# Output path of the final residual: early write of x, accumulating DMA of the normalised result, and an earlier start for the first two groups

A Trainium2 kernel in raw Bass, reviewed for correctness before it was run.

## The reference

~~~python
import numpy as np
import jax
import jax.numpy as jnp
def _softmax(x, axis=-1):
    return jax.nn.softmax(x, axis=axis)
def _gelu(x):
    return jax.nn.gelu(x, approximate=True)
def _silu(x):
    return jax.nn.silu(x)
def _sigmoid(x):
    return jax.nn.sigmoid(x)
def _layernorm(x, axis=-1, eps=1e-05):
    m = jnp.mean(x, axis=axis, keepdims=True)
    v = jnp.var(x, axis=axis, keepdims=True)
    return (x - m) / jnp.sqrt(v + eps)
def _scatter_add(tgt, idx, src, axis=0):
    return tgt.at[idx].add(src)
def _segment_sum(src, seg, n):
    return jax.ops.segment_sum(src, seg, n)
kernel_name = 'mk_sandwich_d1_jaxref_r8_a56e11'
def setup_inputs(seed: int=0):
    np.random.seed(seed)
    _w = jnp.asarray
    def _L0_attn_setup():
        import jax, jax.numpy as jnp
        import numpy as np
        DIM = 128
        BATCH = 4
        SEQ = 512
        key = jax.random.key(seed)
        ks = jax.random.split(key, 5)
        s = 1.0 / np.sqrt(DIM)
        x = jax.random.normal(ks[0], (BATCH, SEQ, DIM), dtype=jnp.float32)
        W_in = jax.random.uniform(ks[1], (DIM, DIM), jnp.float32, -s, s)
        b_in = jax.random.uniform(ks[2], (DIM,), jnp.float32, -s, s)
        W_out = jax.random.uniform(ks[3], (DIM, DIM), jnp.float32, -s, s)
        b_out = jax.random.uniform(ks[4], (DIM,), jnp.float32, -s, s)
        decay = jnp.float32(0.25)
        mix = jnp.float32(0.5)
        return {'x': x, 'W_in': W_in, 'b_in': b_in, 'W_out': W_out, 'b_out': b_out, 'decay': decay, 'mix': mix}
    _L0_attn_in = _L0_attn_setup()
    def _L0_ffn_setup():
        import jax, jax.numpy as jnp
        import numpy as np
        E = 8
        TOPK = 2
        D = 128
        F = 512
        B, S = (2, 64)
        def _gmm(x, W, expert_onehot):
            return jnp.einsum('te,td,edf->tf', expert_onehot, x, W)
        key = jax.random.key(seed)
        k1, k2, k3, k4, k5 = jax.random.split(key, 5)
        scale_d = 1.0 / np.sqrt(D)
        scale_f = 1.0 / np.sqrt(F)
        return {'inputs': jax.random.normal(k1, (B, S, D), jnp.float32), 'gate_kernel': jax.random.normal(k2, (D, E), jnp.float32) * scale_d, 'w0': jax.random.normal(k3, (E, D, F), jnp.float32) * scale_d, 'w1': jax.random.normal(k4, (E, D, F), jnp.float32) * scale_d, 'wo': jax.random.normal(k5, (E, F, D), jnp.float32) * scale_f}
    _L0_ffn_in = _L0_ffn_setup()
    _d = {'L0_attn_x': _L0_attn_in['x'], 'L0_attn_W_in': _L0_attn_in['W_in'], 'L0_attn_b_in': _L0_attn_in['b_in'], 'L0_attn_W_out': _L0_attn_in['W_out'], 'L0_attn_b_out': _L0_attn_in['b_out'], 'L0_attn_decay': _L0_attn_in['decay'], 'L0_attn_mix': _L0_attn_in['mix'], 'L0_ffn_gate_kernel': _L0_ffn_in['gate_kernel'], 'L0_ffn_w0': _L0_ffn_in['w0'], 'L0_ffn_w1': _L0_ffn_in['w1'], 'L0_ffn_wo': _L0_ffn_in['wo']}
    _x0 = _d['L0_attn_x']
    _d['L0_attn_x'] = jax.random.normal(jax.random.fold_in(jax.random.key(seed), 1), (8, 512, 128), dtype=_x0.dtype)
    del _x0
    return _d
def reference(L0_attn_x, L0_attn_W_in, L0_attn_b_in, L0_attn_W_out, L0_attn_b_out, L0_attn_decay, L0_attn_mix, L0_ffn_gate_kernel, L0_ffn_w0, L0_ffn_w1, L0_ffn_wo):
    def _L0_attn_ref(x, W_in, b_in, W_out, b_out, decay, mix):
        import jax, jax.numpy as jnp
        import numpy as np
        DIM = 128
        BATCH = 4
        SEQ = 512
        shifted = jnp.pad(x, ((0, 0), (1, 0), (0, 0)))[:, :-1]
        inp = mix * x + (1.0 - mix) * shifted
        h = jax.nn.relu(jnp.einsum('bsd,ed->bse', inp, W_in) + b_in)
        def step(state, h_t):
            state = state * decay + h_t
            return (state, state)
        h_t_major = jnp.swapaxes(h, 0, 1)
        _, states = jax.lax.scan(step, jnp.zeros((x.shape[0], x.shape[2]), x.dtype), h_t_major)
        states = jnp.swapaxes(states, 0, 1)
        return jnp.einsum('bsd,ed->bse', states, W_out) + b_out
    def _L0_ffn_ref(inputs, gate_kernel, w0, w1, wo):
        import jax, jax.numpy as jnp
        import numpy as np
        E = 8
        TOPK = 2
        D = 128
        F = 512
        B, S = (2, 64)
        def _gmm(x, W, expert_onehot):
            return jnp.einsum('te,td,edf->tf', expert_onehot, x, W)
        dtype = inputs.dtype
        gate_logits = jnp.einsum('bsd,de->bse', inputs, gate_kernel)
        weights, selected_experts = jax.lax.top_k(gate_logits, TOPK)
        weights = jax.nn.softmax(weights.astype(jnp.float32), axis=-1).astype(dtype)
        inputs_2d = jnp.reshape(inputs, (-1, D))
        flat_sel = jnp.ravel(selected_experts)
        sort_idx = jnp.argsort(flat_sel)
        rep = jnp.repeat(inputs_2d, TOPK, axis=0)
        sorted_hidden = jnp.take(rep, sort_idx, axis=0)
        T = flat_sel.shape[0]
        group_sizes = jnp.zeros((E,), jnp.int32).at[flat_sel].add(1)
        expert_ids = jnp.repeat(jnp.arange(E), group_sizes, total_repeat_length=T)
        onehot = jax.nn.one_hot(expert_ids, E, dtype=dtype)
        layer_1 = _gmm(sorted_hidden, w0, onehot)
        layer_2 = _gmm(sorted_hidden, w1, onehot)
        intermediate = jax.nn.silu(layer_1) * layer_2
        layer_3 = _gmm(intermediate, wo, onehot)
        unsort = jnp.take(layer_3, jnp.argsort(sort_idx), axis=0)
        combined = unsort * jnp.ravel(weights)[:, None]
        out = jnp.sum(combined.reshape(-1, TOPK, D), axis=1)
        return out.reshape(inputs.shape).astype(dtype)
    x = L0_attn_x
    x = x + _layernorm(_L0_attn_ref(_layernorm(x, axis=-1), L0_attn_W_in, L0_attn_b_in, L0_attn_W_out, L0_attn_b_out, L0_attn_decay, L0_attn_mix), axis=-1)
    x = x + _layernorm(_L0_ffn_ref(_layernorm(x, axis=-1), L0_ffn_gate_kernel, L0_ffn_w0, L0_ffn_w1, L0_ffn_wo), axis=-1)
    return x
_drawn_inputs = setup_inputs
def setup_inputs(seed=0):
    import zlib
    import numpy as np
    out = dict(_drawn_inputs(seed))
    spreads = {}
    factors = {}
    for name, (base, spread) in spreads.items():
        noise = np.random.default_rng([zlib.crc32(name.encode()), seed]).standard_normal(out[name].shape)
        drawn = base * np.exp(spread * noise) if base else spread * noise
        out[name] = jnp.asarray(drawn.astype(out[name].dtype))
    for name, factor in factors.items():
        out[name] = (out[name] * factor).astype(out[name].dtype)
    return out
~~~

## The kernel before

This version passed the check below.

Parts that the change does not touch are left out, as marked.

~~~python
from contextlib import ExitStack
import concourse.bass as bass
from concourse import mybir
F32 = mybir.dt.float32
F32R = mybir.dt.float32r
BF16 = mybir.dt.bfloat16
I32 = mybir.dt.int32
U32 = mybir.dt.uint32
ALU = mybir.AluOpType
ACT = mybir.ActivationFunctionType
AX = mybir.AxisListType
P = 128
B, S, D = 8, 512, 128
E, F, K = 8, 512, 2
T = B * S
G = S // P
FC = F // P
EPS = 1e-5
REGION = T + P
ROW = D + 2
TILES = T * K // P + E - 1
SPARE = TILES - T * K // P
NO_PAIR = 2 * K * T
WCOLS = E * F
W_CHUNKS = WCOLS // D
BIAS_ROWS = 96
STEP = 8
PHASES = B - 1
FULL_TILES = STEP * (PHASES - 1)
LAST_TILES = TILES - FULL_TILES
OLD_TILES = FULL_TILES + STEP + E - 1
ROUNDS = range(-4, PHASES - 1)
RING = 16
Y_SLOTS = 4
PAIRS = 4
ROOT1, ROOT2, ROOT3 = 5, 4, 3
W_SPLITS = 8
GROUPS = ((0, 1), (1, 3), (3, 5), (5, 7), (7, 8))
def sandwich_kernel(nc, x_in, w_in_in, b_in_in, w_out_in, b_out_in, decay_in, mix_in,
                    gate_in, w0_in, w1_in, wo_in, out):
    ctx = ExitStack()
    with ctx:
        def sb(name, shape, dt=F32):
            return ctx.enter_context(nc.sbuf_tensor("sb_" + name, shape, dt))
        def sem(name):
            return ctx.enter_context(nc.semaphore(name))
        def pair(name, shape, dt=F32):
            return [sb(f"{name}{n}", shape, dt) for n in range(2)]
        expert_rows = nc.dram_tensor("expert_rows", [E * REGION + SPARE * P, ROW], F32)
        pair_rows = nc.dram_tensor("pair_rows", [T * K, D], F32)
# ... lines 51 to 83 left out
        pad_row = sb("pad_row", [P, ROW])
        stats1, stats2, stats3 = (pair(f"stats{n}_", [P, G, 6]) for n in (1, 2, 3))
        mv1, mv2, mv3 = (pair(f"mv{n}_", [P, G, 2]) for n in (1, 2, 3))
        sd1, sd2, sd3 = (pair(f"sd{n}_", [P, G]) for n in (1, 2, 3))
        rs1, rs2, rs3 = (pair(f"rs{n}_", [P, G]) for n in (1, 2, 3))
        nm1, nm3 = (pair(f"nm{n}_", [P, G]) for n in (1, 3))
        nm2 = sb("nm2", [P, B * G])
        early = sb("early", [P, 6 * S])
# ... lines 92 to 131 left out
        y_pair = pair("y_pair", [P, PAIRS], I32)
        x_hi, x_lo = pair("x_hi", [P, P], F32R), pair("x_lo", [P, P], F32R)
        gatedT = pair("gatedT", [P, F])
        silu = [w_raw[:, n * F:(n + 1) * F] for n in (0, 1)]
        gated = [w_raw[:, n * F:(n + 1) * F] for n in (2, 3)]
        pair_cols = G * K * D
        pairs_in = [w_raw[:, 4 * F + n * pair_cols:4 * F + (n + 1) * pair_cols] for n in range(5)]
        pairs_in += [early[:, n * pair_cols:(n + 1) * pair_cols] for n in range(2)]
        pairs_in += [w_raw[:, 4 * F + 5 * pair_cols:4 * F + 6 * pair_cols]]
        def pairs_of(first, end):
            if first in (5, 6):
                return early[:, (first - 5) * pair_cols:(end - 5) * pair_cols]
            at = 4 * F + min(first, 5) * pair_cols
            return w_raw[:, at:at + (end - first) * pair_cols]
        def pair_tile(n, k):
            at = (n % G * K + k) * D
            return pairs_in[n // G][:, at:at + D]
        stats4 = sb("stats4", [P, B * G, 6])
        mv4 = sb("mv4", [P, B * G, 2])
        scaled_var, sd4, inv4, rs4, nm4 = (sb(n, [P, B * G]) for n in (
            "scaled_var", "sd4", "inv4", "rs4", "nm4"))
        bank = [ctx.enter_context(nc.psum_tensor(f"bank{n}", [P, 512], F32)) for n in range(8)]
        p_xeT, p_l1, p_l2, p_gatedT = bank[:4]
        p_y = bank[4:6]
        p_wT = bank[5]
        def p_first(b):
            return bank[4] if b in (1, 3) else bank[6]
        def p_second(b):
            return bank[5] if b == 1 else bank[7]
        def before_in(bank_of, b):
            return max([n for n in range(b) if bank_of(n) is bank_of(b)], default=-1)
        s_x = [sem(f"x_in{n}") for n in range(5)]
        s_small, s_bias_in = sem("small_in"), sem("bias_in")
        s_w_in = [sem("w0_in"), sem("w1_in"), sem("wo_in")]
        s_w_hi, s_w0_lo, s_w1_lo = sem("w_hi"), sem("w0_lo"), sem("w1_lo")
        s_pool_const, s_pool_step, s_const = sem("pool_const"), sem("pool_step"), sem("const")
        s_wT_ps, s_wT = sem("wT_ps"), sem("wT")
        s_apart = sem("waited_apart")
        names_a = ("stats1 mv1 sd1 rs1 xn1 xn1T_ps shifted mixed hidden_ps hidden states attn_ps "
                   "nm1 nm3 stats2 mv2 sd2 rs2 x1 nm2 stats3 mv3 sd3 rs3 xn2 "
                   "xn2T_ps xn2T gate_ps gap top8 choice choice_f onehot taken total "
                   "rank_ps rank place4 place count late1 late2 late3 late_rs1 late_rs2 late_rs3")
        a = {n: sem("a_" + n) for n in names_a.split()}
        s_sent = [sem("rows_sent_even"), sem("rows_sent_odd")]
        s_spare, s_pads = sem("spare_rows"), sem("pads")
        s_b, s_table = sem("table_step"), sem("table")
        names_c = "xeT_ps x_hi x_lo l1_ps l2_ps silu gated gatedT_ps gatedT y_ps y not_first y_pair"
        c = {n: sem("c_" + n) for n in names_c.split()}
        s_rows_in = [sem(f"tile_in{n}") for n in range(RING)]
        s_y_sent = [sem(f"y_sent{n}") for n in range(Y_SLOTS)]
        names_d = "out_end m stats mv scaled sd inv rs nm normed out x1"
        d = {n: sem("d_" + n) for n in names_d.split()}
        s_exp, s_weight = sem("exp"), sem("weight")
        s_pairs_in = [sem(f"pairs_in{n}") for n in range(len(GROUPS))]
        s_out = sem("out_written")
        def wait(eng, s, value):
            if value > 0:
                eng.wait_ge(s, value)
        def wait_apart(eng, s, value):
            eng.wait_ge(s, value).then_inc(s_apart, 1)
        def sent_by(b):
            return 16 * K * G * (b // 2 + 1)
        def tiles_of_phase(p):
            first = STEP * (p - 1)
            return range(first, first + STEP if p < PHASES else TILES)
        def w_split(n):
            size = 2 * W_CHUNKS // W_SPLITS
            return n * size, size
        def subtract_hi(eng, first, size):
            span = slice(first, first + size)
            return eng.tensor_tensor(w_parts[:, span, 1, :], w_raw_chunks[:, span],
                                     w_parts[:, span, 0, :].bitcast(F32), ALU.subtract)
        def x_tile(b, j):
            return x[:, b * G + j, :]
        def sums(n):
            return pair_tile(n, 0)
        def normed_of(first, end):
            return pairs_of(first, end).rearrange("p (n k d) -> p n k d", k=K, d=D)[:, :, 0, :]
        def slots():
            for t in range(STEP * ROUNDS[0], TILES + 5):
                yield t // STEP, t % STEP, t
        def is_tile(t):
            return 0 <= t < TILES
        def is_batch(b):
            return 0 <= b < B
        block = ctx.enter_context(nc.Block())
        @block.sync
        def _(sp):
            tokens = x_in.rearrange("b (j p) d -> p (b j) d", p=P)
            def load_x(n, first, end):
                sp.dma_start(x[:, first * G:end * G],
                             tokens[:, first * G:end * G]).then_inc(s_x[n], 16)
            def load_w(n, w):
                sp.dma_start(w_raw[:, n * WCOLS:(n + 1) * WCOLS].rearrange(
                    "p (e f) -> p e f", e=E), w.rearrange("e d f -> d e f")
                             ).then_inc(s_w_in[n], 16)
            load_x(0, 0, 1)
            sp.dma_start(gate[:], gate_in).then_inc(s_small, 16)
            sp.dma_start(b_rows[:], b_out_in.rearrange("(o n) -> o n", o=1).broadcast_to(
                [BIAS_ROWS, D])).then_inc(s_bias_in, 16)
            load_x(1, 1, 2)
            sp.wait_ge(s_small, 16 * 6)
            load_w(0, w0_in)
            load_x(2, 2, 3)
            load_x(3, 3, 4)
            load_w(1, w1_in)
            load_x(4, 4, B)
            sp.dma_start(w_raw[:, 2 * WCOLS:].rearrange("p (e c n) -> p e c n", e=E, c=FC),
                         wo_in.rearrange("e (c p) n -> p e c n", p=P)).then_inc(s_w_in[2], 16)
            def load_tile(t):
                first = sp.value_load(tile_row_i[0:1, t:t + 1], min_val=0,
                                      max_val=E * REGION + (SPARE - 1) * P)
                sp.dma_start(taken_rows[:, t % RING, :],
                             expert_rows[bass.ds(first, P), :]).then_inc(s_rows_in[t % RING], 16)
            for p in range(1, PHASES + 1):
                if p == PHASES:
                    sp.wait_ge(a["count"], B)
                    for e in range(E):
                        first = sp.value_load(pad_start_i[0:1, e:e + 1], min_val=e * REGION,
                                              max_val=e * REGION + T)
                        sp.dma_start(expert_rows[bass.ds(first, P), :],
                                     pad_row[:]).then_inc(s_pads, 16)
                sp.wait_ge(s_table, p)
                sp.wait_ge(s_sent[p % 2], sent_by(p))
                sp.wait_ge(s_sent[1 - p % 2], sent_by(p - 1))
                if p == PHASES:
                    sp.wait_ge(s_pads, 16 * E)
                    sp.wait_ge(s_spare, 16 * SPARE)
                for t in tiles_of_phase(p):
                    wait(sp, c["y_pair"], (t - RING) // PAIRS + 1)
                    load_tile(t)
            def wait_sent(tiles):
                for n in range(Y_SLOTS):
                    sp.wait_ge(s_y_sent[n], 16 * len(range(n, tiles, Y_SLOTS)))
            wait_sent(OLD_TILES)
            pairs = pair_rows[:].rearrange("(b p n) d -> p b (n d)", b=B, p=P)
            for g, (first, end) in enumerate(GROUPS):
                if end == B:
                    wait_sent(TILES)
                sp.dma_start(pairs_of(first, end).rearrange("p (b n) -> p b n", b=end - first),
                             pairs[:, first:end]).then_inc(s_pairs_in[g], 16)
            results = out.rearrange("b (j p) d -> p b j d", p=P)
            for g, (first, end) in enumerate(GROUPS):
                if g < len(GROUPS) - 1:
                    sp.wait_ge(d["out"], g + 1)
                else:
                    sp.wait_ge(d["out_end"], 1)
                sp.dma_start(results[:, first:end],
                             x[:, first * G:end * G].rearrange("p (b j) d -> p b j d", j=G)
                             ).then_inc(s_out, 16)
            sp.wait_ge(s_out, 16 * len(GROUPS))
        @block.gpsimd
        def _(pool):
            pool.memset(ident[:], 0.0)
            pool.memset(before_b[:], 1.0)
            pool.memset(ones_f[:], 1.0)
            pool.memset(ones_b[:], 1.0)
            pool.memset(pad_row[:], 0.0).then_inc(s_pool_step, 1)
            pool.wait_ge(s_pool_step, 1)
            pool.affine_select(out=ident[:], in_=ident[:], compare_op=ALU.not_equal, fill=1.0,
                               base=0, pattern=[[-1, P]], channel_multiplier=1)
            pool.affine_select(out=before_b[:], in_=before_b[:], compare_op=ALU.is_gt, fill=0.0,
                               base=0, pattern=[[1, P]], channel_multiplier=-1)
            pool.memset(pad_row[:, D:D + 1], float(NO_PAIR))
            pool.iota(expert_i[:], pattern=[[1, E]], base=0, channel_multiplier=0)
            pool.iota(token2_i[:].rearrange("p (b j) -> p b j", b=B),
                      pattern=[[K * S, B], [K, G]], base=0, channel_multiplier=K * G)
            pool.iota(tile_i[:], pattern=[[P, LAST_TILES]], base=0,
                      channel_multiplier=0).then_inc(s_pool_const, 1)
            pool.wait_ge(s_pool_const, 1)
            for n in range(SPARE):
                first = E * REGION + n * P
                pool.dma_start(expert_rows[first:first + P, :], pad_row[:]).then_inc(s_spare, 16)
            def late_power(k, late, b, mv, sd, rs):
                pool.wait_ge(a[f"mv{k}"], b + 1)
                pool.tensor_tensor(sd[:], mv[:, :, 1], eps[:].broadcast_to([P, G]),
                                   ALU.add).then_inc(a[f"late{k}"], 1)
                pool.wait_ge(a[f"late{k}"], late + 1)
                pool.tensor_tensor(rs[:], sd[:], minus_half[:].broadcast_to([P, G]),
                                   ALU.pow).then_inc(a[f"late_rs{k}"], 1)
            def send_row(b, n):
                if not is_batch(b):
                    return
                j, k = n // K, n % K
                if n == 0:
                    wait_apart(pool, a["place"], b + 1)
                pool.indirect_dma_start(
                    expert_rows[:, :],
                    bass.IndirectOffsetOnAxis(ap=place[b % 2][:, k, j:j + 1], axis=0),
                    row[b % 2][:, j, :], None).then_inc(s_sent[b % 2], 16)
            def send_y(t):
                if not is_tile(t):
                    return
                slot, group = t % Y_SLOTS, t // PAIRS
                wait_apart(pool, c["y_pair"], group + 1)
                wait_apart(pool, c["y"], t + 1)
                pool.indirect_dma_start(
                    pair_rows[:, :],
                    bass.IndirectOffsetOnAxis(
                        ap=y_pair[group % 2][:, t % PAIRS:t % PAIRS + 1], axis=0),
                    y_rows[slot][:], None, bounds_check=T * K - 1,
                    oob_is_err=False).then_inc(s_y_sent[slot], 16)
            def a_slot(k, s):
                b1, b2, sent = k + 4, k + 3, k + 2
                if k == -4 and s == 4:
                    for n in range(W_SPLITS // 2):
                        pool.wait_ge(s_w_hi, n + 1)
                        first, size = w_split(n)
                        subtract_hi(pool, first, size // 2)
                        subtract_hi(pool, first + size // 2, size // 2).then_inc(s_w0_lo, 1)
                if s == 0:
                    send_row(sent, 0)
                elif s == 1:
                    if is_batch(b2) and b2 >= ROOT3:
                        late_power(3, b2 - ROOT3, b2, mv3[b2 % 2], sd3[b2 % 2], rs3[b2 % 2])
                    send_row(sent, 1)
                elif s == 2:
                    send_row(sent, 2)
                    send_row(sent, 3)
                elif s == 3:
                    send_row(sent, 4)
                    b = b1 + 1
                    if is_batch(b) and b >= ROOT1:
                        late_power(1, b - ROOT1, b, mv1[b % 2], sd1[b % 2], rs1[b % 2])
                elif s == 4:
                    send_row(sent, 5)
                    send_row(sent, 6)
                elif s == 5:
                    send_row(sent, 7)
                elif s == 7:
                    if is_batch(b1) and b1 >= ROOT2:
                        late_power(2, b1 - ROOT2, b1, mv2[b1 % 2], sd2[b1 % 2], rs2[b1 % 2])
            def one_over_sd(g, first, end):
                pool.wait_ge(d["scaled"], g + 1)
                pool.tensor_tensor(
                    sd4[:, first * G:end * G], scaled_var[:, first * G:end * G],
                    eps[:].broadcast_to([P, (end - first) * G]), ALU.add).then_inc(d["sd"], 1)
                pool.wait_ge(d["sd"], g + 1)
                pool.tensor_tensor(
                    inv4[:, first * G:end * G], sd4[:, first * G:end * G],
                    minus_half[:].broadcast_to([P, (end - first) * G]),
                    ALU.pow).then_inc(d["inv"], 1)
            for k, s, t in slots():
                send_y(t - 4)
                a_slot(k, s)
                if t == OLD_TILES + 8:
                    one_over_sd(0, *GROUPS[0])
            for g, (first, end) in enumerate(GROUPS[:-1]):
                one_over_sd(g + 1, *GROUPS[g + 1])
                pool.wait_ge(d["normed"], g + 1)
                pool.tensor_tensor(x[:, first * G:end * G], x[:, first * G:end * G],
                                   normed_of(first, end), ALU.add).then_inc(d["out"], 1)
        @block.scalar
        def _(act):
            for to, of in ((decay, decay_in), (mix, mix_in)):
                act.dma_start(to[:], of.rearrange("(o n) -> o n", o=1).broadcast_to(
                    [P, 1])).then_inc(s_small, 16)
            act.dma_start(w_in[:], w_in_in).then_inc(s_small, 16)
            act.dma_start(w_out[:], w_out_in).then_inc(s_small, 16)
            act.dma_start(b_in[:], b_in_in.rearrange("(p o) -> p o", o=1)).then_inc(s_small, 16)
            act.wait_ge(s_const, 1)
            def root(k, b, mv, sd):
                act.wait_ge(a[f"mv{k}"], b + 1)
                act.activation(sd[b % 2][:], mv[b % 2][:, :, 1], ACT.Sqrt,
                               bias=eps[:]).then_inc(a[f"sd{k}"], 1)
            def normalise1(b, first, end):
                if first == 0:
                    act.wait_ge(a["nm1"], b + 1)
                for j in range(first, end):
                    last = act.activation(xn1[:, j, :], x_tile(b, j), ACT.Identity,
                                          scale=rs1[b % 2][:, j:j + 1],
                                          bias=nm1[b % 2][:, j:j + 1])
                if end == G:
                    last.then_inc(a["xn1"], 1)
            def shift(b):
                if b == 0:
                    act.wait_ge(s_const, 2)
                act.wait_ge(a["xn1T_ps"], b + 1)
                act.activation(shifted[:, 1:S], p_first(b)[:, 0:S - 1], ACT.Copy,
                               scale=one_minus_mix[:]).then_inc(a["shifted"], 1)
            def relu(b):
                act.wait_ge(a["hidden_ps"], b + 1)
                act.activation(hidden, p_first(b)[:], ACT.Relu,
                               bias=b_in[:]).then_inc(a["hidden"], 1)
            def normalise3(b, first, end):
                n = b % 2
                if first == 0:
                    if b >= 2:
                        act.wait_ge(s_sent[n], sent_by(b - 2))
                    act.activation(row[n][:, :, D], token2_f[:, b * G:(b + 1) * G], ACT.Copy)
                    act.wait_ge(a["nm3"], b + 1)
                for j in range(first, end):
                    last = act.activation(row[n][:, j, 0:D], x_tile(b, j), ACT.Identity,
                                          scale=rs3[n][:, j:j + 1], bias=nm3[n][:, j:j + 1])
                if end == G:
                    last.then_inc(a["xn2"], 1)
            def turned(b):
                act.wait_ge(a["xn2T_ps"], b + 1)
                act.activation(xn2T, p_second(b)[:], ACT.Copy).then_inc(a["xn2T"], 1)
            def round_w(n):
                first, size = w_split(n)
                if n % (W_SPLITS // 2) == 0:
# ... lines 434 to 437 left out
            def a_slot(k, s, part):
# ... lines 439 to 448 left out
                elif part == 1:
# ... lines 450 to 453 left out
                    elif s == 6 and is_batch(b1 + 1):
                        normalise1(b1 + 1, 2, 3)
                else:
                    if s == 1 and 0 <= b2 < ROOT3:
                        root(3, b2, mv3, sd3)
                    elif s == 3 and is_batch(b2):
                        normalise3(b2, 1, G if b2 < ROOT3 else 3)
                    elif s == 4 and b1 + 1 < ROOT1:
                        root(1, b1 + 1, mv1, sd1)
# ... lines 463 to 503 left out
            def normalise4(g, first, end):
                act.wait_ge(d["nm"], g + 1)
                for n in range(first * G, end * G):
                    last = act.activation(sums(n), sums(n), ACT.Identity,
                                          scale=rs4[:, n:n + 1], bias=nm4[:, n:n + 1])
                last.then_inc(d["normed"], 1)
            root(1, 0, mv1, sd1)
            normalise1(0, 0, G)
            for k, s, t in slots():
                first_part(t)
                take_y(t - 4)
                if t == OLD_TILES - 4:
                    act.wait_ge(a["gap"], B)
                    act.activation(weight[:, 1, :], logit_gap[:], ACT.Tanh,
                                   scale=0.5).then_inc(s_exp, 1)
                elif t == TILES + 2:
                    normalise4(0, *GROUPS[0])
                a_slot(k, s, 0)
                gate_curve(t - 1)
                a_slot(k, s, 1)
                gated_turned(t - 2)
                a_slot(k, s, 2)
            for g, (first, end) in enumerate(GROUPS):
                if g:
                    normalise4(g, first, end)
        @block.vector
        def _(dve):
# ... lines 531 to 553 left out
            def split_bias():
# ... lines 555 to 570 left out
                last.then_inc(s_const, 1)
            def mean_var(k, b, mv, of):
                wait_apart(dve, a[f"stats{k}"], b + 1)
                for j in range(G):
                    last = dve.bn_aggr(mv[b % 2][:, j, :], of[b % 2][:, j, :])
                last.then_inc(a[f"mv{k}"], 1)
            def inverse(k, b, root_last, sd, rs):
                if b < root_last:
                    dve.wait_ge(a[f"sd{k}"], b + 1)
                    dve.reciprocal(rs[b % 2][:], sd[b % 2][:]).then_inc(a[f"rs{k}"], 1)
                    dve.wait_ge(a[f"rs{k}"], b + 1)
                else:
                    dve.wait_ge(a[f"late_rs{k}"], b - root_last + 1)
            def minus_mean_over_sd(nm, b, mv, rs):
                return dve.scalar_tensor_tensor(out=nm, in0=mv[b % 2][:, :, 0], scalar=-1.0,
                                                in1=rs[b % 2][:], op0=ALU.mult, op1=ALU.mult)
            def sums1(b):
                if b < len(s_x):
                    dve.wait_ge(s_x[b], 16)
                for j in range(G):
# ... lines 591 to 612 left out
            def residual(b):
                inverse(2, b, ROOT2, sd2, rs2)
                for j in range(G):
                    last = dve.scalar_tensor_tensor(
                        out=x_tile(b, j), in0=p_first(b)[:, j * D:(j + 1) * D],
                        scalar=rs2[b % 2][:, j:j + 1], in1=x_tile(b, j), op0=ALU.mult,
                        op1=ALU.add)
                last.then_inc(a["x1"], 1)
                minus_mean_over_sd(nm2[:, b * G:(b + 1) * G], b, mv2, rs2).then_inc(a["nm2"], 1)
            def add_nm2(b):
# ... lines 623 to 625 left out
                dve.tensor_tensor(x[:, b * G:(b + 1) * G], x[:, b * G:(b + 1) * G],
                                  nm2[:, b * G:(b + 1) * G, None].broadcast_to([P, G, D]),
                                  ALU.add).then_inc(d["x1"], 1)
            def sums3(b):
                wait_apart(dve, a["x1"], b + 1)
                for j in range(G):
                    last = dve.bn_stats(stats3[b % 2][:, j, :], x_tile(b, j))
# ... lines 633 to 671 left out
            def put(b):
# ... lines 673 to 684 left out
                dve.tensor_scalar(count_i[n][:], p_second(b)[:, G * E:(G + 1) * E],
                                  float(P - 1 if b == B - 1 else 0), None,
                                  ALU.add).then_inc(a["count"], 1)
                dve.wait_ge(a["rank"], b + 1)
# ... lines 689 to 717 left out
            def experts_past(p):
                n = len(tiles_of_phase(p))
                done["skip"] = signal(dve.scalar_tensor_tensor(
                    out=skip[:], in0=used[:, 1:], scalar=float(REGION), in1=full[:], op0=ALU.add,
# ... lines 722 to 726 left out
            def experts_of_tiles(p):
                n, tiles = len(tiles_of_phase(p)), tiles_of_phase(p)
                dve.wait_ge(s_b, done["past"])
                done["expert"] = signal(dve.tensor_reduce(
# ... lines 731 to 734 left out
            def rows_skipped(p):
                n, tiles = len(tiles_of_phase(p)), tiles_of_phase(p)
                dve.wait_ge(s_b, done["past_skip"])
                done["skipped"] = signal(dve.tensor_reduce(skipped[:, 0:n], past_skip[:, 0:n, 0:E],
# ... lines 739 to 742 left out
            def rows_of_tiles(p):
                n, tiles = len(tiles_of_phase(p)), tiles_of_phase(p)
                dve.wait_ge(s_b, done["skipped"])
                dve.scalar_tensor_tensor(
# ... lines 747 to 825 left out
            def a_slot(k, s, part):
# ... lines 827 to 901 left out
                elif s == 7 and part == 0:
                    if has1:
                        sums2(b1)
                else:
                    if has1:
                        mean_var(2, b1, mv2, stats2)
# ... lines 908 to 934 left out
            def weights():
# ... lines 936 to 944 left out
                dve.wait_ge(s_weight, 3)
                dve.tensor_tensor(weight[:, 1, :], half1[:], denom[:],
                                  ALU.mult).then_inc(s_weight, 1)
                dve.wait_ge(s_weight, 5)
            def sum_pairs(g, first, end):
                dve.wait_ge(s_pairs_in[g], 16)
                for n in range(first * G, end * G):
                    last = dve.scalar_tensor_tensor(
                        out=sums(n), in0=pair_tile(n, 1),
                        scalar=weight[:, 1, n:n + 1], in1=sums(n), op0=ALU.mult, op1=ALU.add)
                last.then_inc(d["m"], 1)
            def stats_of(g, first, end):
                dve.wait_ge(d["m"], g + 1)
                for n in range(first * G, end * G):
                    last = dve.bn_stats(stats4[:, n, :], sums(n))
                last.then_inc(d["stats"], 1)
            def aggregate(g, first, end):
                dve.wait_ge(d["stats"], g + 1)
                for n in range(first * G, end * G):
                    last = dve.bn_aggr(mv4[:, n, :], stats4[:, n, :])
                last.then_inc(d["mv"], 1)
            def scaled(g, first, end):
                dve.wait_ge(d["mv"], g + 1)
                dve.tensor_tensor(scaled_var[:, first * G:end * G], mv4[:, first * G:end * G, 1],
                                  weight0_square[:, first * G:end * G],
                                  ALU.mult).then_inc(d["scaled"], 1)
            def scale(g, first, end):
                dve.wait_ge(d["inv"], g + 1)
                dve.tensor_tensor(rs4[:, first * G:end * G], inv4[:, first * G:end * G],
                                  weight[:, 0, first * G:end * G], ALU.mult).then_inc(d["rs"], 1)
            def offset(g, first, end):
                dve.wait_ge(d["rs"], g + 1)
                dve.scalar_tensor_tensor(out=nm4[:, first * G:end * G],
                                         in0=mv4[:, first * G:end * G, 0], scalar=-1.0,
                                         in1=rs4[:, first * G:end * G], op0=ALU.mult,
                                         op1=ALU.mult).then_inc(d["nm"], 1)
            sums1(0)
            mean_var(1, 0, mv1, stats1)
            offset1(0)
            constants()
            for k, s, t in slots():
                rest_part(t)
                if k in ROUNDS:
                    a_slot(k, s, 0)
                times_gate_curve(t - 1)
                pairs_of_tiles(t)
                if k in ROUNDS:
                    a_slot(k, s, 1)
                if t == OLD_TILES - 2:
                    weights()
                elif t == OLD_TILES + 6:
                    sum_pairs(0, *GROUPS[0])
                elif t == OLD_TILES + 7:
                    stats_of(0, *GROUPS[0])
                    aggregate(0, *GROUPS[0])
                    scaled(0, *GROUPS[0])
                if t >= FULL_TILES + 4 and t % 2 == 0 and is_batch((t - FULL_TILES) // 2 - 2):
                    add_nm2((t - FULL_TILES) // 2 - 2)
            for g in range(1, len(GROUPS) + 1):
                now, before = (g, *GROUPS[g % len(GROUPS)]), (g - 1, *GROUPS[g - 1])
                if g < len(GROUPS):
                    sum_pairs(*now)
                if g < len(GROUPS):
                    stats_of(*now)
                if g:
                    scale(*before)
                if g < len(GROUPS):
                    aggregate(*now)
                if g:
                    offset(*before)
                if g < len(GROUPS):
                    scaled(*now)
            first, end = GROUPS[-1]
            dve.wait_ge(d["normed"], len(GROUPS))
            dve.tensor_tensor(x[:, first * G:end * G], x[:, first * G:end * G],
                              normed_of(first, end), ALU.add).then_inc(d["out_end"], 1)
        @block.tensor
        def _(pe):
            pe.wait_ge(s_pool_const, 1)
            pe.wait_ge(s_small, 16 * 6)
            pe.transpose(p_wT[:, 0:D], w_in[:], ident[:])
            pe.transpose(p_wT[:, D:2 * D], w_out[:], ident[:]).then_inc(s_wT_ps, 1)
            def turn1(b):
                pe.wait_ge(a["xn1"], b + 1)
                wait(pe, a["x1"], before_in(p_first, b) + 1)
                for j in range(G):
                    last = pe.transpose(p_first(b)[:, j * P:(j + 1) * P], xn1[:, j, :], ident[:])
                last.then_inc(a["xn1T_ps"], 1)
            def times_w_in(b):
                if b == 0:
                    pe.wait_ge(s_wT, 1)
                pe.wait_ge(a["mixed"], b + 1)
                pe.matmul(p_first(b)[:], w_inT[:], mixed, start=True,
                          stop=True).then_inc(a["hidden_ps"], 1)
            def times_w_out(b):
                if b == 0:
                    pe.wait_ge(s_const, 8)
                pe.wait_ge(a["states"], b + 1)
                pe.matmul(p_first(b)[:], ones_b[0:BIAS_ROWS, :],
                          b_parts[:, None, :].broadcast_to([BIAS_ROWS, G, D]), start=True,
                          stop=False)
                for j in range(G):
                    last = pe.matmul(p_first(b)[:, j * D:(j + 1) * D],
                                     states[:, j * P:(j + 1) * P], w_outT[:], start=False,
                                     stop=(j == G - 1))
                last.then_inc(a["attn_ps"], 1)
            def turn2(b):
                pe.wait_ge(a["xn2"], b + 1)
                wait(pe, a["count"], before_in(p_second, b) + 1)
                for j in range(G):
                    last = pe.transpose(p_second(b)[:, j * P:(j + 1) * P], row[b % 2][:, j, 0:D],
                                        ident[:])
                last.then_inc(a["xn2T_ps"], 1)
            def times_gate(b):
                pe.wait_ge(a["xn2T"], b + 1)
                for j in range(G):
                    last = pe.matmul(p_second(b)[:, j * E:(j + 1) * E],
                                     xn2T[:, j * P:(j + 1) * P], gate[:], start=True, stop=True)
                last.then_inc(a["gate_ps"], 1)
            def ranks(b):
                n, p_rank = b % 2, p_second(b)
                pe.wait_ge(a["total"], b + 1)
# ... lines 1067 to 1078 left out
            def a_slot(k, s, part):
                b1, b2 = k + 4, k + 3
                if part == 0:
                    if s == 5 and is_batch(b1) and k >= 0:
                        times_w_out(b1)
                    elif s == 7 and is_batch(b2):
                        ranks(b2)
                else:
                    if s == 1 and is_batch(b1):
                        turn1(b1)
# ... lines 1089 to 1135 left out
            def last_layer(t):
                if not is_tile(t):
                    return
                if t == 0:
                    pe.wait_ge(s_w_in[2], 16)
                    pe.wait_ge(a["x1"], 4)
                elif t == 1:
                    pe.wait_ge(a["count"], 2)
# ... lines 1144 to 1161 left out
_INS = ["L0_attn_x", "L0_attn_W_in", "L0_attn_b_in", "L0_attn_W_out", "L0_attn_b_out",
        "L0_attn_decay", "L0_attn_mix", "L0_ffn_gate_kernel", "L0_ffn_w0", "L0_ffn_w1",
        "L0_ffn_wo"]
def kernel(**inputs):
# ... lines 1166 to 1171 left out
    for name in _INS:
        array = np.ascontiguousarray(inputs[name]).reshape(np.shape(inputs[name]) or (1,))
        arrays["in_" + name] = array
        args.append(nc.dram_tensor("in_" + name, array.shape, _mybir.dt.from_np(array.dtype),
                                   kind="ExternalInput").ap())
    out = nc.dram_tensor("out_dram", (B, S, D), F32, kind="ExternalOutput").ap()
    sandwich_kernel(nc, *args, out)
    r = run_bass_kernel_spmd(nc, [arrays], core_ids=[0])
    return r.results[0]["out_dram"]
~~~

## The change

The change shortens the tail of the kernel. SP writes the finished residual x of batches 0 to 6 to `out` as soon as `add_nm2` has completed it. GpSimd then adds the normalised FFN result straight into `out` with accumulating DMAs, in place of an SBUF addition followed by a store. The statistics of group 1 also move into the last tile slots, and those of group 0 start one slot earlier there, so that less work remains after the loop; the last group keeps the Vector addition and a plain store.

~~~diff
--- before.py
+++ after.py
@@ -178,13 +178,13 @@
         names_c = "xeT_ps x_hi x_lo l1_ps l2_ps silu gated gatedT_ps gatedT y_ps y not_first y_pair"
         c = {n: sem("c_" + n) for n in names_c.split()}
         s_rows_in = [sem(f"tile_in{n}") for n in range(RING)]
         s_y_sent = [sem(f"y_sent{n}") for n in range(Y_SLOTS)]
-        names_d = "out_end m stats mv scaled sd inv rs nm normed out x1"
+        names_d = "out_end m stats mv scaled sd inv rs nm normed x1"
         d = {n: sem("d_" + n) for n in names_d.split()}
         s_exp, s_weight = sem("exp"), sem("weight")
         s_pairs_in = [sem(f"pairs_in{n}") for n in range(len(GROUPS))]
-        s_out = sem("out_written")
+        s_base, s_added, s_out = sem("x_written"), sem("out_added"), sem("out_written")
         def wait(eng, s, value):
             if value > 0:
                 eng.wait_ge(s, value)
         def wait_apart(eng, s, value):
@@ -262,25 +262,26 @@
                     load_tile(t)
             def wait_sent(tiles):
                 for n in range(Y_SLOTS):
                     sp.wait_ge(s_y_sent[n], 16 * len(range(n, tiles, Y_SLOTS)))
+            results = out.rearrange("b (j p) d -> p (b j) d", p=P)
+            for first, end in GROUPS[:-1]:
+                sp.wait_ge(d["x1"], end)
+                sp.dma_start(results[:, first * G:end * G],
+                             x[:, first * G:end * G]).then_inc(s_base, 16)
             wait_sent(OLD_TILES)
             pairs = pair_rows[:].rearrange("(b p n) d -> p b (n d)", b=B, p=P)
             for g, (first, end) in enumerate(GROUPS):
                 if end == B:
                     wait_sent(TILES)
                 sp.dma_start(pairs_of(first, end).rearrange("p (b n) -> p b n", b=end - first),
                              pairs[:, first:end]).then_inc(s_pairs_in[g], 16)
-            results = out.rearrange("b (j p) d -> p b j d", p=P)
-            for g, (first, end) in enumerate(GROUPS):
-                if g < len(GROUPS) - 1:
-                    sp.wait_ge(d["out"], g + 1)
-                else:
-                    sp.wait_ge(d["out_end"], 1)
-                sp.dma_start(results[:, first:end],
-                             x[:, first * G:end * G].rearrange("p (b j) d -> p b j d", j=G)
-                             ).then_inc(s_out, 16)
-            sp.wait_ge(s_out, 16 * len(GROUPS))
+            first, end = GROUPS[-1]
+            sp.wait_ge(d["out_end"], 1)
+            sp.dma_start(results[:, first * G:end * G],
+                         x[:, first * G:end * G]).then_inc(s_out, 16)
+            sp.wait_ge(s_added, 16 * len(GROUPS[:-1]))
+            sp.wait_ge(s_out, 16)
         @block.gpsimd
         def _(pool):
             pool.memset(ident[:], 0.0)
             pool.memset(before_b[:], 1.0)
@@ -373,15 +374,22 @@
                     ALU.pow).then_inc(d["inv"], 1)
             for k, s, t in slots():
                 send_y(t - 4)
                 a_slot(k, s)
-                if t == OLD_TILES + 8:
+                if t == OLD_TILES + 7:
                     one_over_sd(0, *GROUPS[0])
-            for g, (first, end) in enumerate(GROUPS[:-1]):
-                one_over_sd(g + 1, *GROUPS[g + 1])
+                elif t == OLD_TILES + 9:
+                    one_over_sd(1, *GROUPS[1])
+            def add_normed(g, first, end):
+                pool.wait_ge(s_base, 16 * len(GROUPS[:-1]))
                 pool.wait_ge(d["normed"], g + 1)
-                pool.tensor_tensor(x[:, first * G:end * G], x[:, first * G:end * G],
-                                   normed_of(first, end), ALU.add).then_inc(d["out"], 1)
+                pool.dma_start(out.rearrange("b (j p) d -> p (b j) d", p=P)[
+                    :, first * G:end * G], normed_of(first, end),
+                               accum_op=ALU.add).then_inc(s_added, 16)
+            for g in range(2, len(GROUPS)):
+                one_over_sd(g, *GROUPS[g])
+                add_normed(g - 2, *GROUPS[g - 2])
+            add_normed(len(GROUPS) - 2, *GROUPS[-2])
         @block.scalar
         def _(act):
             for to, of in ((decay, decay_in), (mix, mix_in)):
                 act.dma_start(to[:], of.rearrange("(o n) -> o n", o=1).broadcast_to(
@@ -991,30 +999,34 @@
                 if k in ROUNDS:
                     a_slot(k, s, 1)
                 if t == OLD_TILES - 2:
                     weights()
+                elif t == OLD_TILES + 5:
+                    sum_pairs(0, *GROUPS[0])
                 elif t == OLD_TILES + 6:
-                    sum_pairs(0, *GROUPS[0])
-                elif t == OLD_TILES + 7:
                     stats_of(0, *GROUPS[0])
                     aggregate(0, *GROUPS[0])
                     scaled(0, *GROUPS[0])
+                elif t == OLD_TILES + 7:
+                    sum_pairs(1, *GROUPS[1])
+                elif t == OLD_TILES + 8:
+                    stats_of(1, *GROUPS[1])
+                    scale(0, *GROUPS[0])
+                    aggregate(1, *GROUPS[1])
+                    offset(0, *GROUPS[0])
+                    scaled(1, *GROUPS[1])
                 if t >= FULL_TILES + 4 and t % 2 == 0 and is_batch((t - FULL_TILES) // 2 - 2):
                     add_nm2((t - FULL_TILES) // 2 - 2)
-            for g in range(1, len(GROUPS) + 1):
-                now, before = (g, *GROUPS[g % len(GROUPS)]), (g - 1, *GROUPS[g - 1])
-                if g < len(GROUPS):
-                    sum_pairs(*now)
-                if g < len(GROUPS):
-                    stats_of(*now)
-                if g:
-                    scale(*before)
-                if g < len(GROUPS):
-                    aggregate(*now)
-                if g:
-                    offset(*before)
-                if g < len(GROUPS):
-                    scaled(*now)
+            for g in range(2, len(GROUPS)):
+                now, before = (g, *GROUPS[g]), (g - 1, *GROUPS[g - 1])
+                sum_pairs(*now)
+                stats_of(*now)
+                scale(*before)
+                aggregate(*now)
+                offset(*before)
+                scaled(*now)
+            scale(len(GROUPS) - 1, *GROUPS[-1])
+            offset(len(GROUPS) - 1, *GROUPS[-1])
             first, end = GROUPS[-1]
             dve.wait_ge(d["normed"], len(GROUPS))
             dve.tensor_tensor(x[:, first * G:end * G], x[:, first * G:end * G],
                               normed_of(first, end), ALU.add).then_inc(d["out_end"], 1)
~~~

## The check

The check is the build for the chip, then a run in the instruction-level simulator with its race detector on. The run must end, and the outputs must be finite and agree with the reference within bounds. The ways it can end:

A. it passes
B. a data race: two accesses to the same memory (SBUF, PSUM or DRAM) that nothing orders, a PSUM bank conflict among them
C. a semaphore race: a wait that different increments can meet, or an increment or clear that is not ordered with a wait and can change what the wait sees
D. deadlock or hang: instructions wait on each other for ever, whether the build finds the cycle, the simulator stops, or the run times out
E. NaN or inf turns up in an output or on the way
F. wrong values: finite, but they differ from the reference by more than the check allows
G. a read of memory that was never written or still holds another tile's data, or an access out of bounds
H. the build refuses the kernel: no space, an operand or instruction that the hardware rules do not allow, or a check of the builder such as low-precision accumulation
I. the chip stops the program with an error

## The review, before the run

Constants: `TILES` is 71, `FULL_TILES` 48 and `OLD_TILES` 63, and `slots()` runs t from -32 to 75. There are five groups, with ends 1, 3, 5, 7 and 8.

**DRAM `out`, the riskiest buffer.** For batches 0 to 6 it now has two writers: SP's plain DMA and GpSimd's accumulating DMA, which also reads it.
- `pool.wait_ge(s_base, 16 * len(GROUPS[:-1]))` waits for 64. Four DMAs each add 16, so only full completion of all four meets it. Partial increments from several DMAs in flight cannot.
- The four accumulates cover disjoint batches, and none touches batch 7, which SP stores alone. Every accumulated byte has been written first.

**`x` as DMA source.** SP waits `d["x1"]` for 1, 3, 5 and 7. Only `add_nm2` is seen to raise it, in batch order, at t = 52, 54, …, 66. The GpSimd addition into `x` is gone, and the final Vector addition writes only batch 7, so nothing overwrites what the base DMAs read.

**`normed_of` as DMA source.** `pool.wait_ge(d["normed"], g + 1)` follows ScalarE's `normalise4(g)`. No later code shown writes those columns of `w_raw` or `early`. The pairs load of group 4 uses other columns.

**Deadlock, slot by slot.**
- SP needs `d["x1"]` at 7, reached at Vector t = 64, before it loads pairs. All tile loads are issued before that wait. The next wait, `wait_sent(OLD_TILES)`, needs y 62 from GpSimd t = 66.
- Vector `sum_pairs(0)` at t = 68 needs that load, so it depends on GpSimd t = 66 and ScalarE t = 66, both earlier slots.
- GpSimd `one_over_sd(0)` at t = 70 needs `scaled(0)` from Vector t = 69.
- Vector `scale(0)` at t = 71 needs GpSimd t = 70, whose `send_y(66)` comes first and needs ScalarE t = 70.
- GpSimd `one_over_sd(1)` at t = 72 needs `scaled(1)` from Vector t = 71.
- ScalarE `normalise4(0)` at t = 73 needs `offset(0)` from Vector t = 71.
- After the loop, for g = 2, 3, 4, Vector `scale(g-1)` needs `inv` at g, already given. GpSimd `one_over_sd(g)` needs `scaled(g)`, the last step of that Vector iteration, and runs before `add_normed(g-2)`.
- `add_normed(3)` needs `normed` at 4, hence `offset(3)` in the g = 4 iteration. Every edge points backwards, so there is no cycle.

**Counts.** `m`, `stats`, `mv`, `scaled`, `sd`, `inv`, `rs`, `nm` and `normed` each rise five times, in group order. Apart from `normed`, groups 0 and 1 come from the slots and 2 to 4 from the loop, except that `scale` and `offset` of group 1 come from the loop and those of group 4 from the two lines after it. SP's final waits are 64 on `s_added` and 16 on `s_out`, and both are exact. Slots 68 to 72 all exist. The net semaphore change is plus one, at roughly 125 of the 256 on the core, of which some are reserved.

**Same-engine hazards.** The moved calls keep their waits: `stats_of` on `m`, `aggregate` on `stats`, `scaled` on `mv`, `offset` on `rs`. `offset(0)` at t = 71 reads `mv4` columns whose `mv` count was already awaited in `scaled(0)`.

**Layout.** In `"b (j p) d -> p (b j) d"` the b stride is G times the j stride, so the merge is legal; `x_in` is read the same way. `normed_of` gives [128, 4·batches, 128], equal to the slice of `out`. The permuted pair index from `token2_i` matches the pairs load, so tile n and partition p name the same token on both sides.

**Dtypes and engine rules.** `early` is fp32. `w_raw` is loaded by an SP DMA that cannot cast, so it is fp32 too. The Trainium skill's DMA page allows accumulation during DMA only from GpSimd, which is the engine used here. It also warns that an accumulate loses writes landing beside it, which the `s_base` wait excludes. Rows are 512 bytes and a group has at most 1024 of them.

**Numerics.** It is still one fp32 addition per element.

The least trusted place is `pool.dma_start(..., accum_op=ALU.add)` with a strided SBUF source, because it is a new instruction form in this kernel. Nothing shown refuses it.

Chances: A 88%, B 3%, C 1%, D 2%, E 1%, F 1%, G 1%, H 2%, I 1%.

Forecast: A

## The result

The version passed the check.

## An earlier try

An earlier version of this change failed with a semaphore race:

~~~text
SemaphoreRace: SP (I-1270) increments semaphore 223:out_written from 64 to 80 and is not ordered after Pool (I-10930)'s wait for it >= 64, which can be met by Pool (I-1925) (incremented it to 16), Pool (I-1932) (incremented it to 32), Pool (I-1939) (incremented it to 48), Pool (I-1942) (incremented it to 64) and also by Pool (I-1932) (incremented it to 32), Pool (I-1939) (incremented it to 48), Pool (I-1942) (incremented it to 64) and this update: on hardware the wait may pass after either.
~~~

From that version to this one:

~~~diff
--- before.py
+++ after.py
@@ -177,19 +177,19 @@
         s_b, s_table = sem("table_step"), sem("table")
         names_c = "xeT_ps x_hi x_lo l1_ps l2_ps silu gated gatedT_ps gatedT y_ps y not_first y_pair"
         c = {n: sem("c_" + n) for n in names_c.split()}
         s_rows_in = [sem(f"tile_in{n}") for n in range(RING)]
         s_y_sent = [sem(f"y_sent{n}") for n in range(Y_SLOTS)]
         names_d = "out_end m stats mv scaled sd inv rs nm normed x1"
         d = {n: sem("d_" + n) for n in names_d.split()}
         s_exp, s_weight = sem("exp"), sem("weight")
         s_pairs_in = [sem(f"pairs_in{n}") for n in range(len(GROUPS))]
-        s_base, s_out = sem("x_written"), sem("out_written")
+        s_base, s_added, s_out = sem("x_written"), sem("out_added"), sem("out_written")
         def wait(eng, s, value):
             if value > 0:
                 eng.wait_ge(s, value)
         def wait_apart(eng, s, value):
             eng.wait_ge(s, value).then_inc(s_apart, 1)
         def sent_by(b):
             return 16 * K * G * (b // 2 + 1)
         def tiles_of_phase(p):
             first = STEP * (p - 1)
@@ -273,19 +273,20 @@
             for g, (first, end) in enumerate(GROUPS):
                 if end == B:
                     wait_sent(TILES)
                 sp.dma_start(pairs_of(first, end).rearrange("p (b n) -> p b n", b=end - first),
                              pairs[:, first:end]).then_inc(s_pairs_in[g], 16)
             first, end = GROUPS[-1]
             sp.wait_ge(d["out_end"], 1)
             sp.dma_start(results[:, first * G:end * G],
                          x[:, first * G:end * G]).then_inc(s_out, 16)
-            sp.wait_ge(s_out, 16 * len(GROUPS))
+            sp.wait_ge(s_added, 16 * len(GROUPS[:-1]))
+            sp.wait_ge(s_out, 16)
         @block.gpsimd
         def _(pool):
             pool.memset(ident[:], 0.0)
             pool.memset(before_b[:], 1.0)
             pool.memset(ones_f[:], 1.0)
             pool.memset(ones_b[:], 1.0)
             pool.memset(pad_row[:], 0.0).then_inc(s_pool_step, 1)
             pool.wait_ge(s_pool_step, 1)
             pool.affine_select(out=ident[:], in_=ident[:], compare_op=ALU.not_equal, fill=1.0,
@@ -377,19 +378,19 @@
                 if t == OLD_TILES + 7:
                     one_over_sd(0, *GROUPS[0])
                 elif t == OLD_TILES + 9:
                     one_over_sd(1, *GROUPS[1])
             def add_normed(g, first, end):
                 pool.wait_ge(s_base, 16 * len(GROUPS[:-1]))
                 pool.wait_ge(d["normed"], g + 1)
                 pool.dma_start(out.rearrange("b (j p) d -> p (b j) d", p=P)[
                     :, first * G:end * G], normed_of(first, end),
-                               accum_op=ALU.add).then_inc(s_out, 16)
+                               accum_op=ALU.add).then_inc(s_added, 16)
             for g in range(2, len(GROUPS)):
                 one_over_sd(g, *GROUPS[g])
                 add_normed(g - 2, *GROUPS[g - 2])
             add_normed(len(GROUPS) - 2, *GROUPS[-2])
         @block.scalar
         def _(act):
             for to, of in ((decay, decay_in), (mix, mix_in)):
                 act.dma_start(to[:], of.rearrange("(o n) -> o n", o=1).broadcast_to(
                     [P, 1])).then_inc(s_small, 16)
~~~

## Why

**The completion semaphores decided the outcome.** The earlier try differs from the passing version only in semaphores. There the accumulates ended in `accum_op=ALU.add).then_inc(s_out, 16)`, and SP's last store also raised `s_out`.

The tool names a Pool wait for `out_written` at 64. Four Pool increments can meet that wait, or the last three of them together with SP's increment. The wait that SP makes directly before its store is for `d["out_end"]`, which Vector raises, and the tool reports that the store's increment is not ordered after Pool's wait. SP's own `sp.wait_ge(s_out, 16 * len(GROUPS))` asked for 80, the full total, and is not the wait in the message.

Now each new or changed output semaphore has one issuer and is awaited at its full total:
- `s_base` is raised by four SP DMAs, and Pool waits for 64.
- `s_added` is raised by four Pool DMAs, and SP waits for 64.
- `s_out` is raised by one SP DMA, and SP waits for 16.

No printed line of the GpSimd block waits on `s_out`, in either version. Where the Pool wait at 64 came from is not settled. SP and Scalar loads on one semaphore are not refused as such: `s_small` is raised by one SP load and five Scalar loads, and its printed waits ask for all `16 * 6`.

**`out` for batches 0 to 6.** SP writes it, then Pool reads, adds and writes it. `pool.wait_ge(s_base, 16 * len(GROUPS[:-1]))` asks for the total of all four base stores, so all have landed whichever finishes first. A wait of `16 * (g + 1)` would be a slip: with four DMAs on one semaphore, increments of a later store could meet it. That variant was not run. Batch 7 has a single writer in `out`, SP's last store.

**`x` under the base stores.** `sp.wait_ge(d["x1"], end)` asks for 1, 3, 5 and 7. `add_nm2(b)` runs in Vector slot t = 52 + 2b, so the count reaches 7 at t = 64. The later writes to `x` seen in the printed code are the remaining `add_nm2` calls and the final Vector addition to batch 7, and they touch batches that the store in question does not read.

**The source of the accumulate.** `pool.wait_ge(d["normed"], g + 1)` follows the last ScalarE activation of group g, since `normalise4` runs in group order on that engine. Had this wait been dropped, the DMA could have read columns ScalarE was still writing. That was not run.

**Progress.** SP issues every tile load before it waits on `d["x1"]`. `scaled(0)` stands in Vector slot 69 and `one_over_sd(0)` in Pool slot 70. `scale(0)` stands in Vector slot 71 and `normalise4(0)` in ScalarE slot 73. Group 1 follows with `scaled(1)` in Vector slot 71 and `one_over_sd(1)` in Pool slot 72. `slots()` ends at t = 75, so all these slots exist. A condition at `OLD_TILES + 13`, which is 76, would never be true. `one_over_sd(1)` would then be skipped and `inv` would stay at 1: Vector would wait in `scale(1)` for 2, and Pool would wait in `one_over_sd(2)` for a `scaled` count of 3 that Vector could no longer give. That was not run.

**Numbers.** Each element still gets one addition of the normalised value to the residual, for batches 0 to 6 now in the DMA. The passing run shows the values within bounds, but not how closely they match the former SBUF addition.

## On a chip

The pass says nothing of how the accumulating DMA behaves or how long it takes on a chip. The Trainium skill's "DMA: Bandwidth & Descriptors" page says such a DMA reads its destination and writes it later with nothing holding the bytes between, so safety there rests on the full count of `s_base`. The skill's "Debugging Trainium Hangs" page names too many descriptors on the Pool queue as a cause of hangs, and no chip run is shown for these DMAs of up to 1024 rows of 512 bytes.

## The review in hindsight

The forecast was right. One sound step was the `s_base` argument, which holds for the earlier try as well: "Four DMAs each add 16, so only full completion of all four meets it." The slot-by-slot ordering also holds when the slots are counted again.

The check of the final semaphores was thinner. "SP's final waits are 64 on `s_added` and 16 on `s_out`, and both are exact" compares totals with waits, but does not say that each semaphore is raised from one engine only. The earlier try also had a printed total that matched its printed wait, 80 against 80, and it failed. Counting alone would have cleared it. The split into `s_added` and `s_out` was the property to name, and the `then_inc` lines of `add_normed` and of SP's last store showed it.

The review placed its least trust in the `accum_op` DMA as a new instruction form. The run raised no complaint about it, and the earlier try's reported fault lay in the semaphore those DMAs raised.

## What to carry to other kernels

When part of an output moves to another engine's DMAs, list for every completion semaphore which engines raise it and at which values anything waits. A wait below the total that increments from two unordered engines can meet is a semaphore race, even if the printed final wait asks for the full total; one semaphore per issuer removed it here. Before an accumulating DMA, wait for the full count of every DMA that can be in flight on the semaphore of the first write, since with several in flight a partial count does not say whose bytes have landed.
